# A change to a kernel

A Trainium2 kernel in Tile for eight cores. Each change is traced through the code before it is run; then its result is given, and at the end why.

## The inputs

From the reference program:

~~~python
kernel_name = 'mk_audio_tower_d1_tok_audfeat256_r4_3b5fea'
~~~

The reference program's inputs, by name, type and shape, before any split over the cores:

~~~text
x: bfloat16 [4, 750, 128]
L0_tok_kernel: bfloat16 [3, 128, 64]
L0_tok_bias: bfloat16 [64]
L0_tok_beta: bfloat16 [64]
L0_tok_moving_mean: bfloat16 [64]
L0_tok_moving_var: bfloat16 [64]
L0_attn_Wqkv: bfloat16 [64, 1536]
L0_attn_bqkv: bfloat16 [1536]
L0_attn_W0: bfloat16 [512, 64]
L0_attn_b0: bfloat16 [64]
L0_ffn_w1s: bfloat16 [255, 64]
L0_ffn_b1s: bfloat16 [255]
L0_ffn_w2s: bfloat16 [255, 64, 64]
L0_ffn_b2s: bfloat16 [255, 64]
~~~

## The kernel

This version passes the check below.

~~~python
import numpy as np
import ml_dtypes
import concourse.bass as bass
from concourse import mybir
F32 = mybir.dt.float32
BF16 = mybir.dt.bfloat16
F16 = mybir.dt.float16
ALU = mybir.AluOpType
ACTF = mybir.ActivationFunctionType
AX = mybir.AxisListType
HALF = 374
KT = 125
TT = 126
H = 8
D = 64
def input_shard_spec():
    return {}
def _consts():
    a = np.zeros((128, 256), np.float32)
    for col in range(256):
        j = col if col < 127 else col - 1
        if col == 127:
            a[127, col] = -1.0
            continue
        rights = 0
        while j > 0:
            parent = (j - 1) // 2
            right = j == 2 * parent + 2
            a[parent, col] = 1.0 if right else -1.0
            rights += int(right)
            j = parent
        a[127, col] = -float(rights)
    sel = np.zeros((128, 4, 8), np.float32)
    for two in range(2):
        for p in range(4):
            sel[64 * two:64 * two + 64, p, 2 * p + two] = 1.0
    return np.concatenate([np.eye(128, dtype=np.float32), a, sel.reshape(128, 32)], 1).astype(ml_dtypes.bfloat16)
def kernel(tc, ins, outs):
    nc = tc.nc
    V, S, G, T, SP = nc.vector, nc.scalar, nc.gpsimd, nc.tensor, nc.sync
    out = outs[0]
    const_d = nc.inline_tensor(_consts(), name="const_c")
    x = ins["x"][:, :, :].rearrange("b n c -> (b n) c")
    def two_blocks(name, width):
        ap = ins[name][:]
        return bass.AP(ap.tensor, ap.offset, [[width, 128], [127 * width, 2], [1, width]])
    def sv(v, lo, hi):
        return v.with_bounds(min_val=lo, max_val=hi)
    with (
        tc.sbuf_pool(name="w", bufs=1) as W,
        tc.sbuf_pool(name="work", bufs=2) as K,
        tc.psum_pool(name="small", bufs=2) as PS,
    ):
        big = tc.psum_pool(name="big", bufs=3)
        PB = big.__enter__()
        const = W.tile([128, 416], BF16, name="const")
        ident = const[:, 0:128]
        tree = const[:, 128:384]
        xq = W.tile([128, 2, 128], BF16, name="xq")
        xk = W.tile([128, 128], BF16, name="xk")
        xv = W.tile([128, 128], BF16, name="xv")
        xo = W.tile([128, 384], BF16, name="xo")
        kern = W.tile([128, 3, D], BF16, name="kern")
        wq = W.tile([65, 1536], BF16, name="wq")
        bn = W.tile([128, 4, D], BF16, name="bn")
        b0 = W.tile([128, D], BF16, name="b0")
        w0 = W.tile([128, 4, 2, D], BF16, name="w0")
        w1 = W.tile([128, 2, 65], BF16, name="w1")
        w2 = W.tile([128, 2, 4096], BF16, name="w2")
        b2 = W.tile([128, 2, D], BF16, name="b2")
        ET = mybir.EngineType
        eps = W.tile([128, 3], F32, name="eps")
        V.memset(eps[:, 0:1], 1e-3)
        V.memset(eps[:, 1:2], 1e-5)
        V.memset(eps[:, 2:3], float(np.log(4.0)))
        V.memset(xo[96:128, 128:384], 0.0)
        def offsets(pid):
            b, c7 = pid // 2, pid // 7
            q_off = (sv(4 - b % 3, 2, 4), sv(2 - b % 3, 0, 2))
            k_off = sv(2 - (pid * 2 + 1) % 3, 0, 2)
            v_off = sv(4 - (pid * 2 + 2) % 3 - c7 * 3, 0, 4)
            return q_off, k_off, v_off
        inv4 = W.tile([128, D], F32, name="inv4")
        with tc.manual_schedule(engines={ET.Activation}):
            S.preload_act_table_set("natural_log_exp_and_others")
            S.dma_start(out=bn[:, 0, :], in_=ins["L0_tok_moving_var"][None, :].to_broadcast([128, D]))
            S.dma_start(out=const[:], in_=const_d[:, :])
            S.dma_start(out=kern[:], in_=ins["L0_tok_kernel"].rearrange("k c o -> c k o"))
            offs_s = offsets(S.partition_id())
        with tc.manual_schedule(engines={ET.Pool}):
            for i, n in ((1, "L0_tok_bias"), (2, "L0_tok_moving_mean"), (3, "L0_tok_beta")):
                G.dma_start(out=bn[:, i, :], in_=ins[n][None, :].to_broadcast([128, D]))
            G.dma_start(out=wq[64:65, :], in_=ins["L0_attn_bqkv"][None, :])
            gpid = G.partition_id()
            half = sv(gpid % 2, 0, 1)
        with tc.manual_schedule(engines={ET.SP}):
            pid = SP.partition_id()
            b = pid // 2
            row_q = sv(b * 249 + (b // 3) * 3, 0, 750)
            row_k = sv((pid * HALF + 2992) // 3 + (pid // 4) * 2 + 2, 999, 1874)
            row_v = sv((pid * HALF + 5984) // 3 + ((pid + 6) // 8) * 2 + 4 - pid // 7, 1998, 2872)
            row_o = sv(pid * HALF + b * 2, 0, 2624)
            SP.dma_start(out=xq[:126, :, :], in_=x[bass.ds(row_q, 252), :].rearrange("(g p) c -> p g c", p=126))
            SP.dma_start(out=xk[:, :], in_=x[bass.ds(row_k, 128), :])
            SP.dma_start(out=wq[:64, :], in_=ins["L0_attn_Wqkv"][:, :])
            SP.dma_start(out=xv[:, :], in_=x[bass.ds(row_v, 128), :])
            SP.dma_start(out=xo[0:125, :], in_=x[bass.ds(row_o, 375), :].rearrange("(p c) n -> p (c n)", c=3))
            SP.dma_start(out=xo[125:126, 0:128], in_=x[bass.ds(row_o + 375, 1), :])
            w0v = ins["L0_attn_W0"].rearrange("(d p two) o -> two d p o", p=4, two=2)
            for two in range(2):
                SP.dma_start(out=w0[64 * two:64 * two + 64, :, two, :], in_=w0v[two])
            SP.dma_start(out=b0[:], in_=ins["L0_attn_b0"][None, :].to_broadcast([128, D]))
            SP.dma_start(out=w1[:, :, 0:64], in_=two_blocks("L0_ffn_w1s", 64))
            SP.dma_start(out=w1[:, :, 64:65], in_=two_blocks("L0_ffn_b1s", 1))
            SP.dma_start(out=b2[:], in_=two_blocks("L0_ffn_b2s", 64))
            w2f = ins["L0_ffn_w2s"].rearrange("n d o -> n (d o)")
            for part in range(2):
                for blk in range(2):
                    SP.dma_start(out=w2[:, blk, 2048 * part:2048 * part + 2048], in_=w2f[127 * blk:127 * blk + 128, 2048 * part:2048 * part + 2048])
        shift = W.tile([128, D], F32, name="shift")
        shift16 = W.tile([1, D], F16, name="shift16")
        ks = W.tile([128, 3, D], BF16, name="ks")
        ksi = W.tile([128, 3, D], F16, name="ksi")
        lnT = W.tile([65, 4, 128], F16, name="lnT")
        ones = W.tile([1, 128], F16, name="ones")
        ident16 = W.tile([128, 128], F16, name="ident16")
        wr = [W.tile([65, 512], BF16, name=f"wr{c}") for c in range(3)]
        xsA = W.tile([128, 512], BF16, name="xsA")
        ln = [W.tile([128, D], F16, name=f"ln{i}") for i in range(4)]
        st = W.tile([128, 4, 6], F32, name="st")
        mv = W.tile([128, 4, 2], F32, name="mv")
        rs = W.tile([128, 4], F32, name="rs")
        nmr = W.tile([128, 4], F32, name="nmr")
        def reorder(eng_copy, c):
            eng_copy(wr[c][:].rearrange("j (h d) -> j d h", h=8), wq[:, c * 512:c * 512 + 512].rearrange("j (d h) -> j d h", h=8))
        def conv(cv, first, k):
            T.matmul(cv[:TT, 0:D], lhsT=xsA[:, first + k:first + k + TT], rhs=ksi[:, k, :], start=k == 0, stop=False)
        def conv_shift(cv):
            T.matmul(cv[:TT, 0:D], lhsT=ones[:, :TT], rhs=shift16[:], start=False, stop=True)
        with tc.manual_schedule(engines={ET.DVE, ET.Activation, ET.PE}):
            offs_v = offsets(V.partition_id())
            V.memset(lnT[64:65, :, :], 1.0)
            V.memset(ones[:], 1.0)
            V.tensor_copy(ident16[:], ident)
            V.tensor_scalar(ks[:], kern[:], 0.0, 0.5, ALU.is_ge, ALU.subtract)
            S.activation(inv4[:], bn[:, 0, :], ACTF.Ln, bias=eps[:, 0:1])
            S.activation(inv4[:], inv4[:], ACTF.Exp, bias=eps[:, 2:3], scale=-0.5)
            V.tensor_tensor(ksi[:], ks[:], inv4[:, None, :].to_broadcast([128, 3, D]), ALU.mult)
            tp = PS.tile([128, 256], BF16, name="tp", tag="s")
            T.transpose(tp[:, 0:126], xq[:126, 0, :], ident[:126, :126])
            T.transpose(tp[:, 126:252], xq[:126, 1, :], ident[:126, :126])
            V.tensor_scalar(xsA[:, 0:252], tp[:, 0:252], 0.0, 0.5, ALU.is_ge, ALU.subtract)
            tpk = PS.tile([128, 128], BF16, name="tpk", tag="s")
            T.transpose(tpk[:], xk[:, :], ident)
            V.tensor_scalar(xsA[:, 256:384], tpk[:], 0.0, 0.5, ALU.is_ge, ALU.subtract)
            V.tensor_tensor(shift[:], bn[:, 1, :], bn[:, 2, :], ALU.subtract)
            V.tensor_tensor(shift[:], shift[:], inv4[:], ALU.mult)
            V.scalar_tensor_tensor(shift16[:], shift[0:1, :], 0.25, bn[0:1, 3, :], ALU.mult, ALU.add)
            cvs = [PB.tile([128, 512], F32, name="cv", tag="b") for _ in range(3)]
            for i, start in enumerate((0, 124, 256)):
                for k in range(3):
                    conv(cvs[i], start, k)
            for i in range(3):
                conv_shift(cvs[i])
            reorder(S.copy, 0)
            for i in range(3):
                V.bn_stats(st[:TT, i, :], cvs[i][:TT, 0:D])
            for i in range(3):
                V.bn_aggr(mv[:TT, i, :], st[:TT, i, :])
            S.activation(rs[:TT, 0:3], mv[:TT, 0:3, 1], ACTF.Ln, bias=eps[:TT, 1:2])
            S.activation(rs[:TT, 0:3], rs[:TT, 0:3], ACTF.Exp, scale=-0.5)
            reorder(V.tensor_copy, 1)
            V.scalar_tensor_tensor(nmr[:TT, 1:2], mv[:TT, 1:2, 0], -1.0, rs[:TT, 1:2], ALU.mult, ALU.mult)
            V.tensor_scalar(ln[2][:TT, :], cvs[2][:TT, 0:D], mv[:TT, 2, 0:1], rs[:TT, 2:3], ALU.subtract, ALU.mult)
            S.activation(ln[1][:TT, :], cvs[1][:TT, 0:D], ACTF.Identity, bias=nmr[:TT, 1:2], scale=rs[:TT, 1:2])
            V.tensor_scalar(ln[0][:TT, :], cvs[0][:TT, 0:D], mv[:TT, 0, 0:1], rs[:TT, 0:1], ALU.subtract, ALU.mult)
            reorder(S.copy, 2)
            lp = PS.tile([64, 4, 128], F16, name="lp", tag="s")
            for i in (2, 1, 0):
                T.transpose(lp[:, i, :TT], ln[i][:TT, :], ident16[:TT, :TT])
            V.tensor_copy(lnT[:64, 0:3, :TT], lp[:, 0:3, :TT])
        z2T = [W.tile([65, n, 128], F16, name=f"z2T{n}") for n in (2, 1)]
        for t in z2T:
            G.memset(t[:, :, :], 1.0)
        qT = W.tile([128, 2, 4, 392], F16, name="qT")
        kT = W.tile([128, 4, 392], F16, name="kT")
        kz = [W.tile([128, 4, 392], F16, name=f"kz{two}") for two in range(2)]
        vT = W.tile([128, 4, 384], F16, name="vT")
        G.memset(qT[:, :, :, 376:392], 0.0)
        G.memset(vT[:, :, 372:384], 0.0)
        G.memset(kT[:, :, 376:392], 0.0)
        for two in range(2):
            G.memset(kz[two][:, :, 376:392], 0.0)
            G.memset(kz[two][64 - 64 * two:128 - 64 * two, :, 0:376], 0.0)
        G.memset(w0[0:64, :, 1, :], 0.0)
        G.memset(w0[64:128, :, 0, :], 0.0)
        mhalf = W.tile([128, 1], F32, name="mhalf")
        G.memset(mhalf[:], -0.5)
        sel = W.tile([128, 4, 8], F16, name="sel")
        G.tensor_copy(sel[:], const[:, 384:416].rearrange("q (p h) -> q p h", p=4))
        shift_b0 = W.tile([128, D], F32, name="shift_b0")
        G.tensor_scalar(shift_b0[:], shift[:], 0.25, None, ALU.mult)
        G.tensor_tensor(shift_b0[:], shift_b0[:], bn[:, 3, :], ALU.add)
        G.tensor_tensor(shift_b0[:], shift_b0[:], b0[:], ALU.add)
        xsO = W.tile([128, 3, TT], BF16, name="xsO")
        def interleaved(t, p, off, n):
            return t[:, p, bass.ds(off, 3 * n)].rearrange("p (t c) -> p c t", c=3)
        def project(dst, c, p, rhs):
            T.matmul(dst, lhsT=wr[c][:, 128 * p:128 * p + 128], rhs=rhs, start=True, stop=True)
        def q_proj(p, i, pool, tag):
            qp = pool.tile([128, 3, TT], F32, name="qp", tag=tag)
            for c in range(3):
                project(qp[:, c, :], c, p, lnT[:, i, :TT])
            return qp
        def k_proj(p, pool, tag):
            kp = pool.tile([128, 3, TT], F32, name="kp", tag=tag)
            for c in range(3):
                project(kp[:, c, :], c, p, lnT[:, 2, :TT])
            return kp
        def q_store(p, i, qp):
            if i == 0:
                V.tensor_scalar(interleaved(qT[:, 0], p, offs_v[0][0], TT), qp[:], 0.125, None, ALU.mult)
            else:
                S.mul(interleaved(qT[:, 1], p, offs_s[0][1], TT), qp[:], 0.125)
        def k_store(p, kp):
            S.copy(interleaved(kT, p, offs_s[1], TT), kp[:])
            for two in range(2):
                p0 = 64 * two
                G.tensor_copy(kz[two][p0:p0 + 64, p, 2:378], kT[p0:p0 + 64, p, 2:378])
        def qk_proj(p):
            kp = k_proj(p, PS, "s")
            qa = q_proj(p, 0, PS, "s")
            yield
            k_store(p, kp)
            q_store(p, 0, qa)
            qb = q_proj(p, 1, PS, "s")
            yield
            q_store(p, 1, qb)
        def v_tokens():
            tp = PS.tile([128, 128], BF16, name="tpv", tag="s")
            T.transpose(tp[:], xv[:, :], ident)
            yield
            V.tensor_scalar(xsA[:, 384:512], tp[:], 0.0, 0.5, ALU.is_ge, ALU.subtract)
            cvv = PS.tile([128, D], F32, name="cvv", tag="s")
            for k in range(3):
                conv(cvv, 384, k)
            conv_shift(cvv)
            yield
            V.bn_stats(st[:TT, 3, :], cvv[:TT, :])
            yield
            V.bn_aggr(mv[:TT, 3, :], st[:TT, 3, :])
            yield
            S.activation(rs[:TT, 3:4], mv[:TT, 3, 1:2], ACTF.Ln, bias=eps[:TT, 1:2])
            S.activation(rs[:TT, 3:4], rs[:TT, 3:4], ACTF.Exp, scale=-0.5)
            yield
            V.tensor_scalar(ln[3][:TT, :], cvv[:TT, :], mv[:TT, 3, 0:1], rs[:TT, 3:4], ALU.subtract, ALU.mult)
            lpv = PS.tile([64, 128], F16, name="lpv", tag="s")
            T.transpose(lpv[:, :TT], ln[3][:TT, :], ident16[:TT, :TT])
            yield
            V.tensor_copy(lnT[:64, 3, :TT], lpv[:, :TT])
        def v_proj(p):
            vp = PS.tile([128, 3, TT], F32, name="vp", tag="s")
            for c in range(3):
                project(vp[:, c, :], c, p, lnT[:, 3, :TT])
            yield
            if p % 2 == 0:
                V.tensor_copy(interleaved(vT, p, offs_v[2], TT), vp[:])
            else:
                S.copy(interleaved(vT, p, offs_s[2], TT), vp[:])
        hb = W.tile([128, 3, D], F32, name="hb")
        def own_tokens():
            op = PS.tile([128, 3, 128], BF16, name="op", tag="s")
            for c in range(3):
                T.transpose(op[:, c, :TT], xo[:TT, 128 * c:128 * c + 128], ident[:TT, :TT])
            yield
            V.tensor_scalar(xsO[:], op[:, :, :TT], 0.0, 0.5, ALU.is_ge, ALU.subtract)
            oc = PS.tile([128, 3, D], F32, name="oc", tag="s")
            for c in range(3):
                for k in range(3):
                    m, cc = (c + k) // 3, (c + k) % 3
                    T.matmul(oc[:KT, c, :], lhsT=xsO[:, cc, m:m + KT], rhs=ks[:, k, :], start=k == 0, stop=k == 2)
            yield
            V.tensor_tensor(hb[:KT], oc[:KT], inv4[:KT, None, :].to_broadcast([KT, 3, D]), ALU.mult)
            G.tensor_tensor(hb[:KT], hb[:KT], shift_b0[:KT, None, :].to_broadcast([KT, 3, D]), ALU.add)
        w1T = W.tile([65, 2, 128], BF16, name="w1T")
        def tree_weights():
            wp = PS.tile([65, 2, 128], BF16, name="wp", tag="s")
            for blk in range(2):
                T.transpose(wp[:, blk, :], w1[:, blk, :], ident)
            yield
            S.copy(w1T[:], wp[:])
            G.memset(w1T[:64, 0, 127:128], 0.0)
            G.memset(w1T[64:65, 0, 127:128], 1.0)
        Gt = W.tile([128, 3, H, D], F16, name="Gt")
        nm = W.tile([128, 3, H], F32, name="nm")
        sm = W.tile([128, 3, H], F32, name="sm")
        dg = W.tile([128, 3, H], F32, name="dg")
        def g_tile(c):
            gp = PS.tile([128, 512], F32, name="gp", tag="s")
            for p in range(4):
                T.matmul(gp[:KT, 128 * p:128 * p + 128], lhsT=vT[:, p, 4 + c:4 + c + 373:3], rhs=w0[:, p, :, :].rearrange("q t o -> q (t o)"), start=True, stop=True)
            yield
            S.copy(Gt[:KT, c].rearrange("p h o -> p (h o)"), gp[:KT, :])
        def diag_products(c, prods):
            prods[c] = K.tile([128, 4, 128], F16, name="prod", bufs=3)
            qd = qT[:, bass.ds(half, 1), :, 4 + c:4 + c + 373:3][:, 0]
            G.tensor_tensor(prods[c][:, :, :KT], kT[:, :, 2 + c:2 + c + 373:3], qd, ALU.mult)
            yield
        def diag(c, prods):
            dq = PS.tile([128, H], F32, name="dq", tag="s")
            for p in range(4):
                T.matmul(dq[:KT, :], lhsT=prods[c][:, p, :KT], rhs=sel[:, p, :], start=p == 0, stop=p == 3)
            yield
            V.tensor_copy(dg[:KT, c, :], dq[:KT])
        sps = {}
        def scores(u):
            c, h = divmod(u, H)
            p = h // 2
            sp = sps[u] = PB.tile([128, 2, 512], F32, name="sp", tag="b")
            for s in range(2):
                T.matmul(sp[:, s, :374], lhsT=kz[h % 2][:, p, 2 + c:2 + c + 382:3], rhs=qT[:, s, p, 4:378], start=True, stop=True)
        def idle_scores(u):
            for s in range(2):
                T.matmul(sps[u][:, s, 384:512], lhsT=ident, rhs=const[:, 0:128], start=True, stop=True)
        def row_max(u):
            c, h = divmod(u, H)
            V.tensor_reduce(nm[:KT, c, h:h + 1], sps[u][:KT, :, :374], axis=AX.XY, op=ALU.max, negate=True)
        def row_sum(u):
            c, h = divmod(u, H)
            junk = K.tile([128, 2, 374], BF16, name="junk")
            S.activation(junk[:KT], sps.pop(u)[:KT, :, :374], ACTF.Exp, bias=nm[:KT, c, h:h + 1], accum_out=sm[:KT, c, h:h + 1])
        ew = W.tile([128, 3, H], F32, name="ew")
        rw = W.tile([128, 3, H], F32, name="rw")
        aw = W.tile([128, 3, H], F32, name="aw")
        gm = W.tile([128, 3, H, D], F16, name="gm")
        h2 = W.tile([128, 3, D], F32, name="h2")
        z2 = W.tile([128, 3, D], F16, name="z2")
        st2 = W.tile([128, 3, 6], F32, name="st2")
        mv2 = W.tile([128, 3, 2], F32, name="mv2")
        rs2 = W.tile([128, 3], F32, name="rs2")
        hps = {}
        def shifted(c, lo, hi):
            V.tensor_tensor(ew[:KT, c, lo:hi], dg[:KT, c, lo:hi], nm[:KT, c, lo:hi], ALU.add)
        def exps(c, lo, hi):
            S.activation(ew[:KT, c, lo:hi], ew[:KT, c, lo:hi], ACTF.Exp)
        def sums_inv(c, lo, hi):
            V.reciprocal(rw[:KT, c, lo:hi], sm[:KT, c, lo:hi])
        def alphas(c, lo, hi):
            V.tensor_tensor(aw[:KT, c, lo:hi], ew[:KT, c, lo:hi], rw[:KT, c, lo:hi], ALU.mult)
        def gains(c, lo, hi, eng):
            eng.tensor_tensor(gm[:KT, c, lo:hi, :], Gt[:KT, c, lo:hi, :], aw[:KT, c, lo:hi, None].to_broadcast([KT, hi - lo, D]), ALU.mult)
        def mix(c, lo, hi):
            if lo == 0:
                hps[c] = PS.tile([128, D], F32, name="hp", tag="s")
            for h in range(lo, hi):
                T.matmul(hps[c][:], lhsT=ident16[:KT, :], rhs=gm[:KT, c, h, :], start=h == 0, stop=h == H - 1)
        def add_h(c):
            V.tensor_tensor(h2[:KT, c, :], hps.pop(c)[:KT, :], hb[:KT, c, :], ALU.add)
        def norm_stats(cs):
            for c in cs:
                V.bn_stats(st2[:KT, c, :], h2[:KT, c, :])
            for c in cs:
                V.bn_aggr(mv2[:KT, c, :], st2[:KT, c, :])
        def norm_scale(cs, on_act):
            lo, hi = cs[0], cs[-1] + 1
            if on_act:
                S.activation(rs2[:KT, lo:hi], mv2[:KT, lo:hi, 1], ACTF.Ln, bias=eps[:KT, 1:2])
                S.activation(rs2[:KT, lo:hi], rs2[:KT, lo:hi], ACTF.Exp, scale=-0.5)
            else:
                G.tensor_scalar(rs2[:KT, lo:hi], mv2[:KT, lo:hi, 1], 1e-5, None, ALU.add)
                G.tensor_tensor(rs2[:KT, lo:hi], rs2[:KT, lo:hi], mhalf[:KT, 0:1].to_broadcast([KT, hi - lo]), ALU.pow)
        def norm_apply(cs):
            for c in cs:
                V.tensor_scalar(z2[:KT, c, :], h2[:KT, c, :], mv2[:KT, c, 0:1], rs2[:KT, c:c + 1], ALU.subtract, ALU.mult)
        def norm_flip(cs):
            zp = PS.tile([64, 2, 128], F16, name="zp", tag="s")
            for i, c in enumerate(cs):
                T.transpose(zp[:, i, :KT], z2[:KT, c, :], ident16[:KT, :KT])
            return zp
        class Paths:
            def __init__(self, n):
                self.n = n
                self.zT = z2T[0] if n == 2 else z2T[1]
                self.al = W.tile([128, 2, n, 128], F32, name=f"al{n}")
                self.g = W.tile([128, n, 128], BF16, name=f"g{n}")
                self.pw = W.tile([128, 2, n, 128], BF16, name=f"pw{n}")
            def copy(self, zp):
                V.tensor_copy(self.zT[:64, :, :KT], zp[:, 0:self.n, :KT])
            def logits(self):
                self.lg = PS.tile([128, 2, self.n, 128], F32, name="lg", tag="s")
                for blk in range(2):
                    T.matmul(self.lg[:, blk], lhsT=w1T[:, blk, :], rhs=self.zT[:], start=True, stop=True)
            def turns(self):
                V.tensor_scalar(self.g[:], self.lg[:, 0], 0.0, None, ALU.is_gt)
                if self.n == 2:
                    V.tensor_scalar(self.al[:], self.lg[:], -1.0, None, ALU.mult)
            def magnitude_act(self):
                S.activation(self.al[:], self.lg[:], ACTF.Abs)
            def magnitude(self, i):
                V.tensor_tensor(self.al[:, :, i], self.lg[:, :, i], self.al[:, :, i], ALU.max)
            def tree(self):
                self.cp = PS.tile([128, 2, self.n, 128], F32, name="cp", tag="s")
                for blk in range(2):
                    T.matmul(self.cp[:, blk], lhsT=tree[:, 128 * blk:128 * blk + 128], rhs=self.g[:], start=True, stop=True)
            def gelu(self, i):
                S.activation(self.al[:, :, i], self.al[:, :, i], ACTF.Gelu)
            def weights(self, i):
                V.scalar_tensor_tensor(self.pw[:, :, i], self.cp[:, :, i], -0.5, self.al[:, :, i], ALU.is_ge, ALU.mult)
        pws, accs, wes, sums = {}, {}, {}, {}
        def leaf_weights(c, q):
            pw = pws[c]
            wes[c, q] = [PW.tile([128, 512], F32, name="we", tag="we") for _ in range(2)]
            for s in (1, 0):
                for blk in range(2):
                    T.matmul(wes[c, q][s][:], lhsT=pw[:, blk, :], rhs=w2[:, blk, 1024 * q + 512 * s:1024 * q + 512 * s + 512], start=blk == 0, stop=blk == 1)
        def leaf_scale(c, q):
            we = wes.pop((c, q))
            zzs = []
            for s in (1, 0) if (c, q) != (2, 3) else (0, 1):
                src = we[s][:KT, :].rearrange("p (d o) -> p o d", d=8)
                d0 = 16 * q + 8 * s
                xb = z2[:KT, c, None, d0:d0 + 8].to_broadcast([KT, D, 8])
                zz = K.tile([128, D, 8], BF16, name=f"zz{s}", bufs=7)
                if (c, q, s) != (2, 3, 0):
                    ev = K.tile([128, D, 8], BF16, name=f"ev{s}", bufs=3)
                    S.copy(ev[:KT], src)
                    (G if s == 1 and (c, q) != (2, 3) else V).tensor_tensor(zz[:KT], ev[:KT], xb, ALU.mult)
                else:
                    V.tensor_tensor(zz[:KT], src, xb, ALU.mult)
                zzs.append(zz)
            sums[c, q] = zzs[::-1] if c < 2 else zzs
        def leaf_add(c, q):
            if c == 2 and q >= 2:
                return
            a, b_ = sums[c, q]
            V.tensor_tensor(a[:KT], a[:KT], b_[:KT], ALU.add)
            sums[c, q] = a
            if c == 2:
                sums[c, q] = [a]
            elif q % 2 == 1:
                prev = sums.pop((c, q - 1))
                V.tensor_tensor(a[:KT], a[:KT], prev[:KT], ALU.add)
                sums[c, q] = [a]
        def leaf_sum(c, q):
            if q % 2 == 0 and c < 2:
                return
            if q == (0 if c == 2 else 1):
                accs[c] = PS.tile([128, D], F32, name="acc", tag="s")
                for blk in range(2):
                    T.matmul(accs[c][:], lhsT=pws[c][:, blk, :], rhs=b2[:, blk, :], start=blk == 0, stop=False)
            parts = sums.pop((c, q))
            for i, zz in enumerate(parts):
                for dd in range(8):
                    T.matmul(accs[c][:], lhsT=ident[:KT, :], rhs=zz[:KT, :, dd], start=False, stop=q == 3 and i == len(parts) - 1 and dd == 7)
        grp = [list(range(8))]
        mine = [W.tile([128, D], BF16, name=f"mine{c}") for c in range(3)]
        every = [W.tile([128, 8, D], BF16, name=f"every{c}") for c in range(3)]
        for t in mine:
            G.memset(t[96:128, :], 0.0)
        oap = out[:, :, :]
        def send(cc, c):
            cc.remote_dma_broadcast_einops(every[c][:], mine[c][:], remote_sem=cc.sems[c], repeat="R p f -> S p R f")
            cc.wait_inc(cc.sems[c], 16, acquire=[every[c][:]])
            rows = 125 if c < 2 else 124
            SP.dma_start(out=bass.AP(oap.tensor, oap.offset + c * D, [[3 * D, rows], [HALF * D, 8], [1, D]]), in_=every[c][:rows])
        prods = {}
        fibers = {}
        def at(slot, *fs):
            fibers.setdefault(slot, []).extend(fs)
        at(1, qk_proj(3))
        at(3, v_tokens(), diag_products(0, prods))
        at(4, diag_products(1, prods))
        at(5, diag_products(2, prods))
        at(6, own_tokens())
        at(9, diag(0, prods))
        for p in range(4):
            at(10 + p, v_proj(p))
        at(14, diag(1, prods))
        at(15, g_tile(0))
        at(16, g_tile(1))
        at(18, g_tile(2))
        at(17, tree_weights())
        at(20, diag(2, prods))
        pa, pb = Paths(2), Paths(1)
        def late():
            yield
            exps(0, 0, 8)
            shifted(1, 0, 8)
            sums_inv(slice(0, 2), 0, 8)
            yield
            alphas(0, 0, 8)
            gains(0, 0, 8, G)
            exps(1, 0, 8)
            yield
            alphas(1, 0, 8)
            gains(1, 0, 8, G)
            mix(0, 0, 8)
            yield
            add_h(0)
            mix(1, 0, 8)
            yield
            add_h(1)
            norm_stats([0, 1])
            yield
            norm_scale([0, 1], True)
            norm_apply([0, 1])
            zp = norm_flip([0, 1])
            yield
            pa.copy(zp)
            pa.logits()
            shifted(2, 0, 6)
            yield
            exps(2, 0, 6)
            shifted(2, 6, 8)
            pa.turns()
            pa.tree()
            sums_inv(2, 0, 6)
            alphas(2, 0, 6)
            gains(2, 0, 6, G)
        with tc.manual_schedule(engines={ET.PE, ET.Activation, ET.DVE}):
            kp0 = k_proj(0, PS, "s")
            qp0 = [q_proj(0, i, PB, "b") for i in range(2)]
            kp1 = k_proj(1, PS, "s")
            for two, copy, offs in ((0, V.tensor_copy, offs_v), (1, S.copy, offs_s)):
                p0 = 64 * two
                copy(interleaved(kz[two][p0:p0 + 64], 0, offs[1], TT), kp0[p0:p0 + 64])
            for i in range(2):
                q_store(0, i, qp0[i])
            qp1 = q_proj(1, 0, PS, "s")
            scores(0)
            k_store(1, kp1)
            q_store(1, 0, qp1)
            qp1 = q_proj(1, 1, PS, "s")
            scores(1)
            q_store(1, 1, qp1)
            for two in range(2):
                p0 = 64 * two
                G.tensor_copy(kT[p0:p0 + 64, 0, 2:378], kz[two][p0:p0 + 64, 0, 2:378])
            live = [qk_proj(2)]
            next(live[0])
            at(15, late())
            warm = []
            def keep_warm(n):
                for i in range(n):
                    T.matmul(warm[-1][:], lhsT=ident, rhs=w2[:, 0, 512 * i:512 * i + 512], start=True, stop=True)
            for u in range(24):
                row_max(u)
                if u == 12:
                    shifted(0, 0, 8)
                live += fibers.get(u, [])
                live = [f for f in live if next(f, 0) is None]
                row_sum(u)
                if u + 2 < 24:
                    scores(u + 2)
                    idle_scores(u + 2)
                else:
                    if u == 22:
                        warm.append(PB.tile([128, 2, 512], F32, name="warmb", tag="b")[:, 0, :])
                    keep_warm(4 if u == 22 else 2)
            assert not live, live
        big.__exit__(None, None, None)
        with (
            tc.psum_pool(name="leaf", bufs=6) as PW,
            tc.collective(replica_groups=grp, shared_outs=[t[:] for t in every], sems=3) as cc,
            tc.manual_schedule(engines={ET.PE, ET.Activation, ET.DVE}),
        ):
            exps(2, 6, 8)
            pa.magnitude(0)
            sums_inv(2, 6, 8)
            alphas(2, 6, 8)
            gains(2, 6, 8, V)
            pa.magnitude(1)
            warm.append(PW.tile([128, 512], F32, name="warm", tag="we"))
            pa.gelu(0)
            pa.gelu(1)
            mix(2, 0, 8)
            pa.weights(0)
            add_h(2)
            norm_stats([2])
            norm_scale([2], False)
            pa.weights(1)
            norm_apply([2])
            pws[0], pws[1], pws[2] = pa.pw[:, :, 0], pa.pw[:, :, 1], pb.pw[:, :, 0]
            units = [(c, q) for c in range(3) for q in range(4)]
            for n, u in enumerate(units):
                leaf_weights(*u)
                if n == 1:
                    zp = norm_flip([2])
                if n == 2:
                    pb.logits()
                if n == 4:
                    pb.tree()
                if n == 7:
                    leaf_sum(0, 1)
                    leaf_sum(0, 3)
                if n in (9, 10):
                    leaf_sum(1, 2 * n - 17)
                if n == 10:
                    leaf_add(*units[n - 1])
                    V.tensor_tensor(mine[1][:KT, :], accs[1][:KT, :], h2[:KT, 1, :], ALU.add)
                    send(cc, 1)
                leaf_scale(*u)
                if n == 1:
                    pb.copy(zp)
                if n == 2:
                    pb.magnitude_act()
                    pb.turns()
                    pb.gelu(0)
                if n == 5:
                    pb.weights(0)
                if n > 0 and n != 10:
                    leaf_add(*units[n - 1])
                if n == 8:
                    V.tensor_tensor(mine[0][:KT, :], accs[0][:KT, :], h2[:KT, 0, :], ALU.add)
                if n == 9:
                    send(cc, 0)
            for q in range(4):
                leaf_sum(2, q)
            V.tensor_tensor(mine[2][:KT, :], accs[2][:KT, :], h2[:KT, 2, :], ALU.add)
            send(cc, 2)
~~~

## The check

Each version is built for the chip and then run in the instruction-level simulator with its race detector on. The run must end, and the outputs must be finite and agree with the reference within bounds. A version can fail by a data race, a semaphore race, a deadlock, NaN or inf, wrong values, a read of memory that it has not written, or a refusal by the build. The simulator fills memory that was never written with NaN and refuses most reads of bytes that still belong to an earlier tile. Tile gives a tile its slot at its first write; tiles of one tag take their slots in the order in which the code first writes them, while other ready work may be reordered; a deadlock over slots is found when the kernel is built. The race detector takes semaphore waits and drains, with what follows from them, as order. Queue order serves between TensorE's matmuls and transposes, except in the row-tile case below; on another engine it does not order a compute instruction's write after an earlier compute instruction's read, whatever the distance. It also counts as data races, when nothing orders them, two engines on one PSUM bank and 32-partition quadrant, reads included; two matmuls from different row tiles of one tiling mode into one bank and quadrant; and two Pool instructions in which different Q7 cores both read or both write the same 16 partitions, the cores being counted from each operand's start partition. A wait on an engine's compute instruction covers its earlier compute instructions. Most reads of SBUF or PSUM bytes last written under another tensor's name are refused, padding included.

## Change 1, to the kernel above

~~~diff
--- before.py
+++ after.py
@@ -153,6 +153,11 @@
             tpk = PS.tile([128, 128], BF16, name="tpk", tag="s")
             T.transpose(tpk[:], xk[:, :], ident)
             V.tensor_scalar(xsA[:, 256:384], tpk[:], 0.0, 0.5, ALU.is_ge, ALU.subtract)
+            tpv = PS.tile([128, 128], BF16, name="tpv", tag="s")
+            T.transpose(tpv[:], xv[:, :], ident)
+            V.tensor_scalar(xsA[:, 384:512], tpv[:], 0.0, 0.5, ALU.is_ge, ALU.subtract)
+            lp = PS.tile([64, 4, 128], F16, name="lp", tag="s")
+            cvv = PS.tile([128, D], F32, name="cvv", tag="s")
             V.tensor_tensor(shift[:], bn[:, 1, :], bn[:, 2, :], ALU.subtract)
             V.tensor_tensor(shift[:], shift[:], inv4[:], ALU.mult)
             V.scalar_tensor_tensor(shift16[:], shift[0:1, :], 0.25, bn[0:1, 3, :], ALU.mult, ALU.add)
@@ -162,6 +167,9 @@
                     conv(cvs[i], start, k)
             for i in range(3):
                 conv_shift(cvs[i])
+            for k in range(3):
+                conv(cvv, 384, k)
+            conv_shift(cvv)
             reorder(S.copy, 0)
             for i in range(3):
                 V.bn_stats(st[:TT, i, :], cvs[i][:TT, 0:D])
@@ -169,13 +177,16 @@
                 V.bn_aggr(mv[:TT, i, :], st[:TT, i, :])
             S.activation(rs[:TT, 0:3], mv[:TT, 0:3, 1], ACTF.Ln, bias=eps[:TT, 1:2])
             S.activation(rs[:TT, 0:3], rs[:TT, 0:3], ACTF.Exp, scale=-0.5)
+            V.bn_stats(st[:TT, 3, :], cvv[:TT, :])
+            V.bn_aggr(mv[:TT, 3, :], st[:TT, 3, :])
             reorder(V.tensor_copy, 1)
             V.scalar_tensor_tensor(nmr[:TT, 1:2], mv[:TT, 1:2, 0], -1.0, rs[:TT, 1:2], ALU.mult, ALU.mult)
             V.tensor_scalar(ln[2][:TT, :], cvs[2][:TT, 0:D], mv[:TT, 2, 0:1], rs[:TT, 2:3], ALU.subtract, ALU.mult)
             S.activation(ln[1][:TT, :], cvs[1][:TT, 0:D], ACTF.Identity, bias=nmr[:TT, 1:2], scale=rs[:TT, 1:2])
             V.tensor_scalar(ln[0][:TT, :], cvs[0][:TT, 0:D], mv[:TT, 0, 0:1], rs[:TT, 0:1], ALU.subtract, ALU.mult)
             reorder(S.copy, 2)
-            lp = PS.tile([64, 4, 128], F16, name="lp", tag="s")
+            S.activation(rs[:TT, 3:4], mv[:TT, 3, 1:2], ACTF.Ln, bias=eps[:TT, 1:2])
+            S.activation(rs[:TT, 3:4], rs[:TT, 3:4], ACTF.Exp, scale=-0.5)
             for i in (2, 1, 0):
                 T.transpose(lp[:, i, :TT], ln[i][:TT, :], ident16[:TT, :TT])
             V.tensor_copy(lnT[:64, 0:3, :TT], lp[:, 0:3, :TT])
@@ -237,23 +248,6 @@
             yield
             q_store(p, 1, qb)
         def v_tokens():
-            tp = PS.tile([128, 128], BF16, name="tpv", tag="s")
-            T.transpose(tp[:], xv[:, :], ident)
-            yield
-            V.tensor_scalar(xsA[:, 384:512], tp[:], 0.0, 0.5, ALU.is_ge, ALU.subtract)
-            cvv = PS.tile([128, D], F32, name="cvv", tag="s")
-            for k in range(3):
-                conv(cvv, 384, k)
-            conv_shift(cvv)
-            yield
-            V.bn_stats(st[:TT, 3, :], cvv[:TT, :])
-            yield
-            V.bn_aggr(mv[:TT, 3, :], st[:TT, 3, :])
-            yield
-            S.activation(rs[:TT, 3:4], mv[:TT, 3, 1:2], ACTF.Ln, bias=eps[:TT, 1:2])
-            S.activation(rs[:TT, 3:4], rs[:TT, 3:4], ACTF.Exp, scale=-0.5)
-            yield
-            V.tensor_scalar(ln[3][:TT, :], cvv[:TT, :], mv[:TT, 3, 0:1], rs[:TT, 3:4], ALU.subtract, ALU.mult)
             lpv = PS.tile([64, 128], F16, name="lpv", tag="s")
             T.transpose(lpv[:, :TT], ln[3][:TT, :], ident16[:TT, :TT])
             yield
@@ -312,9 +306,10 @@
                 T.matmul(dq[:KT, :], lhsT=prods[c][:, p, :KT], rhs=sel[:, p, :], start=p == 0, stop=p == 3)
             yield
             V.tensor_copy(dg[:KT, c, :], dq[:KT])
+        order = [(c, 2 * p + two) for p in range(4) for c in range(2) for two in range(2)] + [(2, h) for h in range(H)]
         sps = {}
         def scores(u):
-            c, h = divmod(u, H)
+            c, h = order[u]
             p = h // 2
             sp = sps[u] = PB.tile([128, 2, 512], F32, name="sp", tag="b")
             for s in range(2):
@@ -323,10 +318,10 @@
             for s in range(2):
                 T.matmul(sps[u][:, s, 384:512], lhsT=ident, rhs=const[:, 0:128], start=True, stop=True)
         def row_max(u):
-            c, h = divmod(u, H)
+            c, h = order[u]
             V.tensor_reduce(nm[:KT, c, h:h + 1], sps[u][:KT, :, :374], axis=AX.XY, op=ALU.max, negate=True)
         def row_sum(u):
-            c, h = divmod(u, H)
+            c, h = order[u]
             junk = K.tile([128, 2, 374], BF16, name="junk")
             S.activation(junk[:KT], sps.pop(u)[:KT, :, :374], ACTF.Exp, bias=nm[:KT, c, h:h + 1], accum_out=sm[:KT, c, h:h + 1])
         ew = W.tile([128, 3, H], F32, name="ew")
@@ -467,30 +462,32 @@
         fibers = {}
         def at(slot, *fs):
             fibers.setdefault(slot, []).extend(fs)
-        at(1, qk_proj(3))
-        at(3, v_tokens(), diag_products(0, prods))
-        at(4, diag_products(1, prods))
-        at(5, diag_products(2, prods))
-        at(6, own_tokens())
-        at(9, diag(0, prods))
-        for p in range(4):
-            at(10 + p, v_proj(p))
-        at(14, diag(1, prods))
-        at(15, g_tile(0))
-        at(16, g_tile(1))
-        at(18, g_tile(2))
-        at(17, tree_weights())
-        at(20, diag(2, prods))
+        at(0, qk_proj(1))
+        at(1, v_tokens())
+        at(2, qk_proj(2))
+        at(6, qk_proj(3))
+        for slot, p in ((4, 0), (5, 1), (8, 2), (9, 3)):
+            at(slot, v_proj(p))
+        for c in range(3):
+            at(9 + c, diag_products(c, prods))
+            at(12 + c, g_tile(c))
+        at(10, own_tokens())
+        at(12, diag(0, prods))
+        at(13, diag(1, prods))
+        at(15, tree_weights())
+        at(16, diag(2, prods))
         pa, pb = Paths(2), Paths(1)
         def late():
+            shifted(0, 0, 8)
             yield
             exps(0, 0, 8)
+            sums_inv(0, 0, 8)
             shifted(1, 0, 8)
-            sums_inv(slice(0, 2), 0, 8)
             yield
             alphas(0, 0, 8)
             gains(0, 0, 8, G)
             exps(1, 0, 8)
+            sums_inv(1, 0, 8)
             yield
             alphas(1, 0, 8)
             gains(1, 0, 8, G)
@@ -501,9 +498,10 @@
             yield
             add_h(1)
             norm_stats([0, 1])
-            yield
-            norm_scale([0, 1], True)
+            norm_scale([0, 1], False)
+            yield
             norm_apply([0, 1])
+            yield
             zp = norm_flip([0, 1])
             yield
             pa.copy(zp)
@@ -520,40 +518,32 @@
         with tc.manual_schedule(engines={ET.PE, ET.Activation, ET.DVE}):
             kp0 = k_proj(0, PS, "s")
             qp0 = [q_proj(0, i, PB, "b") for i in range(2)]
-            kp1 = k_proj(1, PS, "s")
             for two, copy, offs in ((0, V.tensor_copy, offs_v), (1, S.copy, offs_s)):
                 p0 = 64 * two
                 copy(interleaved(kz[two][p0:p0 + 64], 0, offs[1], TT), kp0[p0:p0 + 64])
             for i in range(2):
                 q_store(0, i, qp0[i])
-            qp1 = q_proj(1, 0, PS, "s")
+            V.tensor_scalar(ln[3][:TT, :], cvv[:TT, :], mv[:TT, 3, 0:1], rs[:TT, 3:4], ALU.subtract, ALU.mult)
             scores(0)
-            k_store(1, kp1)
-            q_store(1, 0, qp1)
-            qp1 = q_proj(1, 1, PS, "s")
             scores(1)
-            q_store(1, 1, qp1)
             for two in range(2):
                 p0 = 64 * two
                 G.tensor_copy(kT[p0:p0 + 64, 0, 2:378], kz[two][p0:p0 + 64, 0, 2:378])
-            live = [qk_proj(2)]
-            next(live[0])
-            at(15, late())
+            live = []
+            at(14, late())
             warm = []
             def keep_warm(n):
                 for i in range(n):
                     T.matmul(warm[-1][:], lhsT=ident, rhs=w2[:, 0, 512 * i:512 * i + 512], start=True, stop=True)
             for u in range(24):
                 row_max(u)
-                if u == 12:
-                    shifted(0, 0, 8)
+                if u + 2 < 24:
+                    scores(u + 2)
+                    idle_scores(u + 2)
                 live += fibers.get(u, [])
                 live = [f for f in live if next(f, 0) is None]
                 row_sum(u)
-                if u + 2 < 24:
-                    scores(u + 2)
-                    idle_scores(u + 2)
-                else:
+                if u >= 22:
                     if u == 22:
                         warm.append(PB.tile([128, 2, 512], F32, name="warmb", tag="b")[:, 0, :])
                     keep_warm(4 if u == 22 else 2)
~~~

### Trace

1. Hunks in order.
   - Front section: tiles `tpv`, `lp`, `cvv` are requested on tag "s"; a V write goes to `xsA[:, 384:512]`.
   - `conv(cvv, 384, k)` and `conv_shift(cvv)` are added after the `cvs` convs.
   - `bn_stats`/`bn_aggr` into row 3 of `st`/`mv`; two activations into `rs[:, 3:4]`; the `lp` request moves up.
   - `v_tokens` keeps only `lpv` and the copy into `lnT[:64, 3]`.
   - `order` replaces `divmod(u, H)` in `scores`, `row_max`, `row_sum`.
   - Fiber slots change: `qk_proj(1)` becomes a fiber at 0, and `v_tokens`, `diag_products`, `g_tile` and others move.
   - `late()` begins with `shifted(0, 0, 8)`, splits `sums_inv`, and uses `norm_scale([0, 1], False)`.
   - Prologue: the projections and stores for p=1 are removed; `ln[3]` is written there.
   - Loop: `scores(u + 2)` and `idle_scores(u + 2)` move ahead of the fibers and of `row_sum(u)`.

2. Front tag "s", two one-bank slots. First writes on PE run `tp` (slot 0), `tpk` (1), `tpv` (0), `cvv` (1), `lp` (0). Each reuse needs a V read already in the code: `tp` into `xsA[:, 0:252]`, `tpk` into 256:384, `tpv` into 384:512. The request order `lp` then `cvv` does not matter, since a slot comes at the first write. Next is `kp0`, which takes slot 0 once `V.tensor_copy(lnT[:64, 0:3, :TT], ...)` has read `lp`. `cvv` keeps slot 1 until the `ln[3]` instruction, which stands in the prologue before any further "s" tile. No cycle appears here.

3. Operands of the added front work. `xv` is loaded by `SP.dma_start(out=xv[:, :], ...)` in full. The last conv slice is `xsA[:, 386:512]`, inside 512 columns and fully written. `ksi`, `ones` and `shift16` are written earlier in DVE program order. `rs[:TT, 3:4]` comes from `mv[:TT, 3, 1:2]`, aggregated earlier. `lnT[64:65]` was set to 1.0. Sources and destinations all have writers.

4. Tag "b", three two-bank slots; with "s" that makes 6 + 2 = 8 banks, unchanged. Allocation runs `cv` ×3, `qp0` ×2, `sp0`, `sp1`, then `sp2` at u=0. `sp2` needs a `qp0` slot, released by `q_store(0, i, ...)` written above. At u=1 `sp3` needs `sp0` gone, and `row_sum(0)` ended trip 0. In general `scores(u + 2)` needs `row_sum(u - 1)`, from the previous trip. Moving scores earlier therefore costs no deadlock over these slots. `warmb` at u=22 needs `sp21`, freed by `row_sum(21)`.

5. Does each fiber deliver its data before the moved `scores`? `order` gives u=0..3 p=0 (c 0,0,1,1), u=4..7 p=1, u=8..11 p=2, u=12..15 p=3, and u=16..23 c=2. First trips of `qk_proj(1)`, listed at slot 0:
   - u=0: `row_max(0)`, `scores(2)`, then the first `next`: `k_proj(1)` and `qa`.
   - u=1: `row_max(1)`, `scores(3)`, then the second `next`: `k_store(1, kp)`, `q_store(1, 0, qa)`, and `qb` projected.
   - u=2: `row_max(2)`, `scores(4)`, and only then the third `next`: `q_store(p, 1, qb)`.

   Unit 4 is `(0, 2)`, so p=1. It issues `rhs=qT[:, s, p, 4:378]` for s = 0 and 1. For s=1 that is `qT[:, 1, 1, 4:378]`.

6. Who writes `qT[:, 1, 1, ...]` before that? The Pool memset covers `qT[:, :, :, 376:392]` only. The removed lines `qp1 = q_proj(1, 1, PS, "s")` and `q_store(1, 1, qp1)` used to write it in the prologue. The sole remaining writer is `S.mul(interleaved(qT[:, 1], p, offs_s[0][1], TT), qp[:], 0.125)`, written after `scores(4)`. Tile records accesses in code order, so the matmul is a read with a later write; the store waits for the read rather than the reverse. Columns 4 to 375 have no earlier writer on any schedule.

7. Does another order rescue it? The block lists PE, Activation and DVE under `manual_schedule`, and the reader precedes the writer in the code. `qT` sits in pool `W` with bufs=1 and this pool opens first, so those bytes are unwritten rather than a former tile's. The stationary side, `kz[0][:, 1]`, was filled by `k_store(1, kp)` at u=1, so only the q half is missing.

8. The later pairs. `qk_proj(2)` runs at u=2,3,4 and `scores(8)` is issued at u=6. `qk_proj(3)` runs at 6,7,8 and `scores(12)` at u=10. Both have slack, so the defect is confined to units 4 and p=1.

9. Fiber slots on "s". At u=1 `qb` and `lpv` share two slots after `kp` and `qa` are read; u=2 stores both before `qk_proj(2)` takes two; u=12 holds `gp` and `dq`; u=17 holds `dq` for c=2 and `hp` for c=0. No trip needs a third. `late()` starts at u=14 and ends on its tenth `next` at u=23, so `assert not live` holds.

10. Late data. `vT` is complete at u=10, before `g_tile(0)` at 12. `shifted(0)` at u=14 has `row_max` of units 12 and 13 and `dg` for c=0 from u=13. `sums_inv(1)` at u=16 follows `row_sum(15)`. `shifted(2, 0, 6)` at u=22 has unit 21. The `False` branch of `norm_scale` uses Pool on SBUF operands only, `rs2`, `mv2` and `mhalf`. These places hold.

11. Weighing: the build finds no slot cycle in the printed lines, so the run should reach `scores(4)`. Its s=1 matmul then reads `qT[:, 1, 1, 4:376]`, which nothing has written. The simulator holds NaN there, so NaN in unit 4's scores is the same fault's visible effect; the read itself is met first. It is certain on every schedule. The forecast is a failure by reading memory never written.

Verdict before the run: it reads memory that it has not written, or goes out of bounds (chance of passing: 3 in 100).

### Result

The version read memory that it had not written, or went out of bounds.

~~~text
concourse.bass_interp.WorkerFailure: Worker process crashed during simulation: 1 (exit code 1), 2 (exit code 1), 3 (exit code 1), 4 (exit code 1), 5 (exit code 1), 6 (exit code 1), 7 (exit code 1), 8 (exit code 1)
Worker 1 raised RuntimeError: Attempt to read data for sbuf tensor qT_256 (id: 42) accessed memory that's partially uninitialized
(The other workers' errors are in this exception's `raised`, and on stderr.)
~~~

## Trying a fix

Steps 5 and 6 found this fault. The message's `qT_256` is the tile `qT`, read by `scores(4)` at u=2 before `q_store(1, 1, qb)`. The repair must advance that store one trip, keeping the scores ahead of the fibers; later pairs already have slack.

~~~diff
--- before.py
+++ after.py
@@ -463,5 +463,4 @@
         def at(slot, *fs):
             fibers.setdefault(slot, []).extend(fs)
-        at(0, qk_proj(1))
         at(1, v_tokens())
         at(2, qk_proj(2))
@@ -530,5 +529,6 @@
                 p0 = 64 * two
                 G.tensor_copy(kT[p0:p0 + 64, 0, 2:378], kz[two][p0:p0 + 64, 0, 2:378])
-            live = []
+            live = [qk_proj(1)]
+            next(live[0])
             at(14, late())
             warm = []
~~~

The stages of `qk_proj(1)` now run in the prologue, at u=0 and at u=1, so both query halves are written before `scores(4)`. In the prologue its two "s" tiles follow the reads of `kp0` and `cvv`; at u=1 `qb` is read before `lpv` is written. No third slot is needed. A later race or wrong value, hidden by the early stop, remains the main risk. Chance of passing: 86 in 100.

The patched version passed the check.

The patched version passed, so storing the p=1 query half at u=1 removes the refused read; it was not run on a chip. The patch cures the fault and leaves the scores ahead of the fibers. It gives up the first advance of `qk_proj(1)` as loop work: `k_proj(1)` and `qa` return to the prologue. Writing `scores(u + 2)` after the fibers again would also put the store ahead of the read, at the cost of that part of the change (not run).

## Why change 1 failed

The check's rule decides the case: a matmul's read of SBUF bytes that have not been written is refused. Tile does not move the store ahead of the read, since it makes a later write wait for an earlier read. In the kernel before the change, `q_store(1, 1, qp1)` in the prologue protected these lines.

A chip would be harmed: the matmul would take stale SBUF bytes into the scores that `row_max` and `row_sum` use (not run).

The trace in hindsight. The forecast was right. Steps 5 and 6 decided it. The result settles that the read is refused before any NaN is reported. The slot counts of steps 2 and 4 are kept by the patched version, which alters only when p=1 is projected and stored. Of step 9 only the opening trips move, since `qb` is then projected at u=0 and stored at u=1 before `lpv` is written. The pass also bears out steps 8 and 10: the later pairs and the late data needed no change.

To carry over. When a change moves a consumer ahead of the generator steps in an unrolled loop, list for each generator the trip of its last store and compare it with the trip in which the first reader is written, including every half of the operand. Where the two trips are the same, as at u=2 here, compare their order within the trip.
